# A change to a kernel

A Trainium2 kernel in raw Bass. Each change is traced through the code before it is run; then its result is given, and at the end why.

## The inputs

From the reference program:

~~~python
kernel_name = 'mk_adj_preln_d2_adj_r2_3a23d5'
_drawn_inputs = setup_inputs
def setup_inputs(seed: int=0):
    np.random.seed(seed)
    _w = jnp.asarray
    def _rec_inputs():
        import jax
        import jax.numpy as jnp
        _gk = jax.random.key(seed)
        x = -0.000929 + 1 * jax.random.normal(jax.random.fold_in(_gk, 1), (4096, 128), jnp.float32)
        _a = jax.random.bernoulli(jax.random.fold_in(_gk, 2), 0.00390625, (4096, 4096))
        _a = jnp.logical_or(_a, jnp.eye(4096, dtype=bool))
        _af = _a.astype(jnp.float32)
        adj = _af
        return (x, adj)
    x, adj = _rec_inputs()
    def _L0_gnn_setup():
        import jax, jax.numpy as jnp
        import numpy as np
        N, DIN, DOUT = (4096, 128, 128)
        NEG = -9000000000000000.0
        ALPHA = 0.2
        key = jax.random.key(seed)
        kx, ka, kw, ks, kr = jax.random.split(key, 5)
        X = jax.random.normal(kx, (N, DIN), dtype=jnp.float32)
        A = (jax.random.uniform(ka, (N, N)) < 0.01).astype(jnp.float32)
        A = A.at[jnp.arange(N), jnp.arange(N)].set(1.0)
        lim_w = float(np.sqrt(6.0 / (DIN + DOUT)))
        W = jax.random.uniform(kw, (DOUT, DIN), jnp.float32, -lim_w, lim_w)
        b = jnp.zeros((DOUT,), jnp.float32)
        lim_a = float(np.sqrt(6.0 / (DOUT + 1)))
        a_s = jax.random.uniform(ks, (DOUT, 1), jnp.float32, -lim_a, lim_a)
        a_r = jax.random.uniform(kr, (DOUT, 1), jnp.float32, -lim_a, lim_a)
        return {'X': X, 'A': A, 'W': W, 'b': b, 'a_s': a_s, 'a_r': a_r}
    _L0_gnn_all = _L0_gnn_setup()
    _L0_gnn_in = {k: v for k, v in _L0_gnn_all.items() if k in ('W', 'b', 'a_s', 'a_r')}
    del _L0_gnn_all
    def _L1_gnn_setup():
        import jax, jax.numpy as jnp
        import numpy as np
        N, D = (4096, 128)
        EDGE_PROB = 0.005
        COS_EPS = 1e-08
        key = jax.random.key(seed)
        kx, ka = jax.random.split(key)
        x = jax.random.normal(kx, (N, D), dtype=jnp.float32)
        adj = (jax.random.uniform(ka, (N, N)) < EDGE_PROB).astype(jnp.float32)
        return {'t': jnp.float32(0.0), 'x': x, 'adj': adj, 'alpha': jnp.float32(0.5), 'beta': jnp.float32(1.0)}
    _L1_gnn_all = _L1_gnn_setup()
    _L1_gnn_in = {k: v for k, v in _L1_gnn_all.items() if k in ('t', 'alpha', 'beta')}
    del _L1_gnn_all
    return {'x': x, 'adj': adj, 'L0_gnn_W': _L0_gnn_in['W'], 'L0_gnn_b': _L0_gnn_in['b'], 'L0_gnn_a_s': _L0_gnn_in['a_s'], 'L0_gnn_a_r': _L0_gnn_in['a_r'], 'L1_gnn_t': _L1_gnn_in['t'], 'L1_gnn_alpha': _L1_gnn_in['alpha'], 'L1_gnn_beta': _L1_gnn_in['beta']}
def setup_inputs(seed=0):
    import zlib
    import numpy as np
    out = dict(_drawn_inputs(seed))
    spreads = {'L0_gnn_b': (0.0, 0.1)}
    factors = {}
    for name, (base, spread) in spreads.items():
        noise = np.random.default_rng([zlib.crc32(name.encode()), seed]).standard_normal(out[name].shape)
        drawn = base * np.exp(spread * noise) if base else spread * noise
        out[name] = jnp.asarray(drawn.astype(out[name].dtype))
    for name, factor in factors.items():
        out[name] = (out[name] * factor).astype(out[name].dtype)
    return out
~~~

## The kernel

This version passes the check below. Parts that the changes do not touch are left out, as marked.

~~~python
from contextlib import ExitStack
import concourse.bass as bass
from concourse import mybir
ALU = mybir.AluOpType
ACT = mybir.ActivationFunctionType
F32 = mybir.dt.float32
F16 = mybir.dt.float16
BF16 = mybir.dt.bfloat16
U8 = mybir.dt.uint8
U16 = mybir.dt.uint16
AX = mybir.AxisListType
P = 128
SLOPE = 0.2
LN_EPS = 1e-5
COS_EPS = 1e-8
HN_SCALE = 256.0
DH_SCALE = 1024.0
H_SCALE = 64.0
EDGE = 4.0
Y_SCALE = 16.0
def gat_then_cosine_diffusion(nc, x, adjT, WT, params, out):
    N, D = x.shape
    T = N // P
    CW = 1024
    C = N // CW
    R = CW // P
    HW = CW // 2
    RH = R // 2
    A = D + 1
    BK = 3
    NT = C * T
    SLOTS = 4
    ASLOTS = 4
    TP = T // 2
    assert D == P and N == C * CW
    assert T * EDGE < 256
    def bank(r):
        return r // BK, (r % BK) * A
    BANKS = [(k, min(BK, R - BK * k)) for k in range((R + BK - 1) // BK)]
    def wait(engine, semaphore, value):
        if not (isinstance(value, int) and value <= 0):
            engine.wait_ge(semaphore, value)
    with ExitStack() as ctx:
        def sb(name, shape, dt=F32):
            return ctx.enter_context(nc.sbuf_tensor(name, shape, dt))
        def sem(name):
            return ctx.enter_context(nc.semaphore(name))
        adj8 = sb("adj8", [P, NT, CW], U8)
# ... lines 49 to 52 left out
        wt = sb("wt", [P, 2, CW])
# ... lines 54 to 64 left out
        dis = sb("dis", [P, T])
# ... lines 66 to 69 left out
        disd = sb("disd", [P, T])
# ... lines 71 to 76 left out
        def col(k):
            return sc[:, k:k + 1]
        def row(ap, t):
            return ap[:, bass.ds(t, 1), :].squeeze(1)
        def flat(ap):
            return ap.rearrange("p a b -> p (a b)")
        SHIFT = 16
# ... lines 84 to 96 left out
        wtr = wk[:, 4 * P + 8:4 * P + 8 + A]
        ws_sb = wk[:, 6 * P:7 * P]
        adj_pairs = flat(adj8[:, :, :]).bitcast(U16).rearrange("p (n i) -> p n i", i=HW)
        dh = flat(stage[:, :, :]).bitcast(F16).rearrange("p (t k d) -> p t k d", k=2, d=D)
        yp = flat(stage[:, 0:2, :]).bitcast(F16).rearrange("p (b k i) -> p b k i", b=2, k=2)
        fin = flat(stage[:, 2:4, :])[:, 0:R * A].rearrange("p (r a) -> p r a", a=A)
        hnT = flat(gbuf[:, :, :])[:, 0:N].bitcast(F16).rearrange("p (k i) -> p k i", k=2)
        hn = flat(degs[:, :, :]).bitcast(F32).rearrange("p (t d) -> p t d", d=D)
        tot = degb[:, :].bitcast(F32)[:, 0:A]
        a16 = flat(wt[:, :, :]).bitcast(BF16).rearrange("p (s i) -> p s i", s=2 * ASLOTS)
        hparts = wt[:, 1, :].bitcast(F16).rearrange("p (k t d) -> p k t d", k=2, d=D)
        ps = ctx.enter_context(nc.psum_tensor("ps", [P, 8, 512], F32))
        def area(k):
            return flat(ps[:, 2 * k:2 * k + 2, :])
        def first_bank(c):
            return 4 * (c % 2)
        def acc(fb, r, width):
            b, o = bank(r)
            return ps[:, fb + b, o:o + width]
        def accs(fb, k, n):
            return ps[:, fb + k, 0:n * A].rearrange("p (r a) -> p r a", a=A)
        THIRD_UNTIL = 14
        def buffers(n):
            return 3 if n < (C - 1) * T + THIRD_UNTIL else 2
        def weights(n):
            b = n % buffers(n)
            return wt3 if b == 2 else wt[:, b, :]
# ... lines 124 to 129 left out
        pow_done = sem("pow_done")
# ... lines 131 to 151 left out
        p_used = sem("p_used")
        count_step = sem("count_step")
        degb_ready = sem("degb_ready")
        deg_psum = sem("deg_psum")
        acc_free = sem("acc_free")
        h1_ready = sem("h1_ready")
        ssq_ready = sem("ssq_ready")
        dh_hi = sem("dh_hi")
        dh_lo = sem("dh_lo")
        a16_dve = sem("a16_dve")
        a16_act = sem("a16_act")
        a16_used = sem("a16_used")
        d_free = [sem(f"d_free{k}") for k in range(2)]
        d_step = sem("d_step")
        hn_ready = sem("hn_ready")
        hnT_psum = sem("hnT_psum")
        hnT_hi = sem("hnT_hi")
        hnT_lo = sem("hnT_lo")
        hp_hi = sem("hp_hi")
        hp_ready = sem("hp_ready")
        tot_psum = sem("tot_psum")
# ... lines 173 to 182 left out
        xt = x.rearrange("(t p) d -> p t d", p=P)
        ot = out.rearrange("(t p) d -> p t d", p=P)
        at = adjT.rearrange("(t p) (c i) -> c t p i", p=P, i=CW)
        POW_LN0 = [q + 1 for q in range(C)]
        def POW_DIS(c):
            return C + 2 * c + 1
        def POW_LN1(c):
            return C + 2 * c + 2
        POW_NORM = (3 * C + 1, 3 * C + 2)
        FIRST_GROUPS = [(hf, 2 * q + g) for q in range(T // (2 * ASLOTS)) for hf in range(2) for g in range(2)]
        FIRST_DONE = [ASLOTS * (1 + max(k for k, (h, _) in enumerate(FIRST_GROUPS) if h == hf)) for hf in range(2)]
        def last(c):
            return isinstance(c, int) and c == C - 1
        def a16_slot(c, hf, g, s, place):
            if place is None:
                return s, (2 * c + hf) * T + g * ASLOTS + s - (ASLOTS - 1)
            return (place % 2) * ASLOTS + s, (place - 2) * ASLOTS + s + 1
        H_BANK = (4, 4, 0, 4)
        G_PARTS = [(0, 2), (2, R)] + [(q * R, (q + 1) * R) for q in range(1, C)]
        block = ctx.enter_context(nc.Block())
        @block.sync
        def _(sp):
            sp.dma_start(par_sb, params).then_inc(w_loaded, 16)
            sp.dma_start(wtr[:, 0:D], WT).then_inc(w_loaded, 16)
            for q in range(C):
                sp.dma_start(res[:, q * R:(q + 1) * R, :], xt[:, q * R:(q + 1) * R, :]).then_inc(x_loaded[q], 16)
            def load(c, g, first):
                for s in range(SLOTS):
                    if not first:
                        sp.wait_ge(adj_kept, c * T + g * SLOTS + s - (SLOTS - 1))
                    sp.dma_start(stage[:, s, :], at[c, g * SLOTS + s]).then_inc(stage_loaded[s], 16)
# ... lines 214 to 225 left out
        def _(pool):
# ... lines 227 to 240 left out
            for k, (dst, src, w) in enumerate(asks):
                pool.wait_ge(pow_asked, k + 1)
                nc.gpsimd.tensor_tensor(dst[:, w], pow_in[:, src, w], half[:, w], ALU.pow).then_inc(pow_done, 1)
        @block.scalar
        def _(act):
            def normalize(dst, t):
                return nc.scalar.activation(dst, res[:, t, :], ACT.Relu, bias=nmr[:, t:t + 1], scale=rstd[:, t:t + 1])
            act.wait_ge(wprod_ready, 1)
            nc.scalar.activation(wtr[:, D:A], ps[:, 7, 128:129], ACT.Copy).then_inc(wprod_kept, 1)
            nc.scalar.activation(brow[:, D:A], ps[:, 7, 130:131], ACT.Copy).then_inc(wprod_kept, 1)
            nc.scalar.activation(col(C_BAS), ps[:, 7, 131:132], ACT.Copy).then_inc(wprod_kept, 1)
            nc.scalar.activation(ws_sb, ps[:, 7, 0:P], ACT.Copy).then_inc(wprod_kept, 1)
            nc.scalar.activation(col(C_EMA), alpha, ACT.Exp, scale=-1.0).then_inc(scal_ready, 1)
            def keep(g, slots=range(SLOTS)):
                for s in slots:
                    act.wait_ge(stage_loaded[s], 16 * g + 16)
                    nc.scalar.activation(adj8[:, g * SLOTS + s, :], stage[:, s, :], ACT.Copy,
                                         scale=EDGE).then_inc(adj_kept, 1)
            def norm0(q):
                act.wait_ge(nmr_ready, q + 1)
                for t in range(q * R, (q + 1) * R):
                    ins = normalize(h0[:, t, :], t)
                ins.then_inc(h0_ready[q], 1)
            def keep_h0T(q):
                act.wait_ge(h0T_psum, q + 1)
                nc.scalar.activation(h0T[:, q * CW:(q + 1) * CW], area(q % 2), ACT.Copy).then_inc(h0T_ready, 1)
            norm0(0)
            keep(0, (0,))
# ... lines 269 to 277 left out
            def c_exp(q):
                act.wait_ge(s_psum, q + 1)
                nc.scalar.activation(cb[:, q * CW:(q + 1) * CW], area(0 if q == 0 else 2), ACT.Exp, bias=col(C_MBS),
                                     scale=-(1 - SLOPE)).then_inc(c_raw, 1)
            GC = T // SLOTS
# ... lines 283 to 287 left out
            for q in range(1, C):
                with act.Fori(3 * q - 1, 3 * q + 2) as g:
                    keep(g)
                c_exp(q)
            def norm1(c, rows=range(R)):
                act.wait_ge(nmr_ready, 3 + c)
                for r in rows:
                    ins = normalize(h1[:, c * R + r, :], c * R + r)
                if R - 1 in rows:
                    ins.then_inc(h1_ready, 1)
            AHEAD = 5
            with act.Fori(3 * C - 1, GC + AHEAD) as g:
                keep(g)
            act.wait_ge(g_ready, len(G_PARTS))
            for c in range(C - 1):
                norm1(c)
                with act.Fori((c + 1) * GC + AHEAD, min((c + 2) * GC + AHEAD, C * GC - 1)) as g:
                    keep(g)
            act.wait_ge(p_used, (C - 1) * T + THIRD_UNTIL)
            keep(C * GC - 1)
            def dis_h(q, rows=range(R)):
                act.wait_ge(pow_done, POW_DIS(q))
                for r in rows:
                    t = q * R + r
                    ins = nc.scalar.activation(dh[:, t, 0, :], h1[:, t, :], ACT.Copy, scale=dis[:, t:t + 1])
                if R - 1 in rows:
                    ins.then_inc(dh_hi, 1)
            def squares(q):
                act.wait_ge(h1_ready, q + 1)
                if q >= 1:
                    act.wait_ge(ssq_ready, q)
                squared = area(1 if q < C - 1 else 2)
                for t in range(R):
                    ins = nc.scalar.activation(squared[:, t * D:(t + 1) * D], h1[:, q * R + t, :], ACT.Square,
                                               accum_out=ssq[:, q * R + t:q * R + t + 1])
                ins.then_inc(ssq_ready, 1)
            act.wait_ge(adj_kept, NT)
            for q in range(C - 1):
                dis_h(q)
            act.wait_ge(acc_free, C - 1)
            for q in range(C - 1):
                squares(q)
            def widen(c, hf, g, place=None):
                for s in range(ASLOTS // 2, ASLOTS):
                    slot, used = a16_slot(c, hf, g, s, place)
                    wait(act, a16_used, used)
                    nc.scalar.activation(a16[:, slot, :], adj8[:, c * T + g * ASLOTS + s, hf * HW:(hf + 1) * HW],
                                         ACT.Copy).then_inc(a16_act, 1)
            def make_hn(c, hf):
                for t in range(RH):
                    tile = c * R + hf * RH + t
                    ins = nc.scalar.activation(hn[:, t, :], row(h1, tile), ACT.Copy, scale=invn[:, bass.ds(tile, 1)])
                ins.then_inc(hn_ready, 1)
            def hnT_high(sub, hf):
                act.wait_ge(hnT_psum, sub)
                w = bass.ds((sub - 1) * HW, HW)
                nc.scalar.activation(hnT[:, 0, w], ps[:, 4 + hf, :], ACT.Copy).then_inc(hnT_hi, 1)
            def high_hp(c):
                nc.scalar.activation(hparts[:, 0, :, :], h1[:, bass.ds(c * R, R), :], ACT.Copy,
                                     scale=H_SCALE).then_inc(hp_hi, 1)
            def beside_diffusion(c, hf):
                widen(c, hf, 0)
                hnT_high(2 * c + hf, 1 - hf)
                for g in range(1, GC):
                    widen(c, hf, g)
                    if g == 3:
                        make_hn(c, hf)
                    if g == 4 and hf == 0:
                        high_hp(c - 1)
                    if g == 4 and hf == 1 and last(c):
                        high_hp(c)
            for place, (hf, g) in enumerate(FIRST_GROUPS):
                if place < 2:
                    act.wait_ge(p_used, NT - 1 + place)
                if place == 6:
                    norm1(C - 1, range(R // 2))
                if place == 7:
                    norm1(C - 1, range(R // 2, R))
                if place == 8:
                    act.wait_ge(h1_ready, C)
                    dis_h(C - 1, range(R // 2))
                if place == 9:
                    dis_h(C - 1, range(R // 2, R))
                if place == 10:
                    squares(C - 1)
                if place == 11:
                    act.wait_ge(pow_done, POW_NORM[0])
                    act.wait_ge(degb_ready, C)
                    make_hn(0, 0)
                widen(0, hf, g, place)
            hnT_high(1, 0)
            make_hn(0, 1)
            act.wait_ge(pow_done, POW_NORM[1])
            with act.Fori(1, C - 1) as c:
                beside_diffusion(c, 0)
                beside_diffusion(c, 1)
            beside_diffusion(C - 1, 0)
            beside_diffusion(C - 1, 1)
            hnT_high(2 * C, 1)
            def expo(n, par):
                act.wait_ge(z_ready, n + 1)
                nc.scalar.activation(area(par), area(par), ACT.Exp, bias=col(C_NB),
                                     scale=col(C_BSC)).then_inc(q_ready, 1)
            def y_high(n, par):
                act.wait_ge(y_ready, n + 1)
                wait(act, y_used, n - 1)
                nc.scalar.activation(yp[:, par, 0, :], wt[:, par, :], ACT.Copy,
                                     scale=Y_SCALE).then_inc(yhi_ready, 1)
            act.wait_ge(a16_used, 2 * NT)
            expo(0, 0)
            expo(1, 1)
            y_high(0, 0)
            expo(2, 0)
            y_high(1, 1)
            def keep_sums(c):
                wait(act, out_ready, c)
                for k, n in BANKS:
                    if k < len(BANKS) - 1:
                        act.wait_ge(sums_ready, c * (len(BANKS) - 1) + k + 1)
                    else:
                        act.wait_ge(y_used, (c + 1) * T)
                    nc.scalar.activation(fin[:, k * BK:k * BK + n, :], accs(4, k, n), ACT.Copy).then_inc(sums_kept, 1)
            for c in range(C):
                if c >= 1:
# ... lines 412 to 425 left out
        def _(pe):
# ... lines 427 to 431 left out
            def keep_clock(n):
                for _ in range(n):
                    pe.matmul(ps[:, 3, 0:P], ones16[:, :], ones16[:, :], start=True, stop=True)
            def turn_h0(q):
                pe.wait_ge(h0_ready[q], 1)
                if q >= 2:
                    pe.wait_ge(h0T_ready, q - 1)
                for t in range(R):
                    mm = pe.transpose(area(q % 2)[:, t * P:(t + 1) * P], h0[:, q * R + t, :], ident[:, :])
                mm.then_inc(h0T_psum, 1)
            def project(q):
                pe.wait_ge(h0T_ready, q + 1)
                if q == 0:
                    pe.wait_ge(wprod_kept, 4)
                if q == 2:
                    pe.wait_ge(h0T_ready, C)
                elif q >= 1:
                    pe.wait_ge(H_kept, (q + 1) // 2)
                for t in range(R):
                    mm = pe.matmul(acc(H_BANK[q], t, A), h0T[:, (q * R + t) * P:(q * R + t + 1) * P], wtr,
                                   start=True, stop=True)
                mm.then_inc(H_psum, 1)
            def scores(q, parts=range(CW // 512)):
                for f in parts:
                    mm = pe.matmul(ps[:, (0 if q == 0 else 4) + f, :], ws_sb,
                                   h0T[:, q * CW + f * 512:q * CW + (f + 1) * 512], start=True, stop=True)
                if CW // 512 - 1 in parts:
                    mm.then_inc(s_psum, 1)
            keep_clock(110)
            turn_h0(0)
# ... lines 462 to 477 left out
            def attend(c, k, k0=0):
                fb = first_bank(c)
                for t in (2 * k, 2 * k + 1):
                    n = c * T + t
                    pe.wait_ge(p_ready, 2 * k0 + n + 1)
                    for r in range(R):
                        mm = pe.matmul(acc(fb, r, A), weights(n)[:, r * P:(r + 1) * P], row(gbuf, 2 * k0 + t),
                                       start=t == 0 and isinstance(k0, int) and r % BK == 0, stop=False,
                                       skip_group_check=True)
                    mm.then_inc(p_used, 1)
            def attend_three(c, k, k0=0):
                for m in range(k, k + 3):
                    attend(c, m, k0)
            def degrees(c):
                pe.wait_ge(degb_ready, c + 1)
                for r in range(R):
                    mm = pe.matmul(ps[:, first_bank(c) + 3, r:r + 1], degb[:, r * P:(r + 1) * P], onesb[:, 0:1],
                                   start=r == 0, stop=r == R - 1, skip_group_check=True)
                mm.then_inc(deg_psum, 1)
            for c in range(C):
                if c == 0:
# ... lines 499 to 511 left out
                else:
                    if c == 1:
                        pe.wait_ge(c_raw, C)
                    else:
                        pe.wait_ge(acc_free, c - 1)
                    for k in range(4):
                        attend(c, k)
                        if k == 1:
                            degrees(c - 1)
                    done = 4
                    if c == C - 1:
                        attend_three(c, done)
                        done = THIRD_UNTIL // 2
                with pe.Fori(0, (TP - done) // 3) as kk:
                    attend_three(c, done, 3 * kk)
            degrees(C - 1)
            def diffuse(c, hf, t, place=None):
                s = t % ASLOTS
                if place is None:
                    slot, before = s, (2 * c + hf) * (T // 2) + (t - s) // 2
                else:
                    slot, before = (place % 2) * ASLOTS + s, place * (ASLOTS // 2)
                pe.wait_ge(a16_dve if s < ASLOTS // 2 else a16_act, before + s % (ASLOTS // 2) + 1)
                if t % R == 0:
                    pe.wait_ge(dh_lo, t // R + 1)
                for r in range(RH):
                    mm = pe.matmul(ps[:, 2 * hf + r // 2, (r % 2) * 2 * D:(r % 2 + 1) * 2 * D],
                                   a16[:, slot, r * P:(r + 1) * P], dh[:, t, :, :].rearrange("p k d -> p (k d)"),
                                   start=t == 0 and r % 2 == 0, stop=t == T - 1, skip_group_check=True)
                mm.then_inc(a16_used, 1)
            def turn_hn(c, hf):
                pe.wait_ge(hn_ready, 2 * c + hf + 1)
                for t in range(RH):
                    mm = pe.transpose(ps[:, 4 + hf, t * P:(t + 1) * P], hn[:, t, :], ident[:, :])
                mm.then_inc(hnT_psum, 1)
            def diffuse_half(c, hf):
                pe.wait_ge(d_free[hf], c)
                for t in range(T - ASLOTS):
                    diffuse(c, hf, t)
                turn_hn(c, hf)
                for t in range(T - ASLOTS, T):
                    diffuse(c, hf, t)
            pe.wait_ge(acc_free, C - 1)
            pe.wait_ge(ssq_ready, C - 1)
            for k, (hf, g) in enumerate(FIRST_GROUPS):
                for s in range(ASLOTS):
                    diffuse(0, hf, g * ASLOTS + s, k)
                if g == T // ASLOTS - 1:
                    turn_hn(0, hf)
            with pe.Fori(1, C) as c:
                diffuse_half(c, 0)
                diffuse_half(c, 1)
            def cosine(c, t, n, par):
                wait(pe, y_ready, n - 1)
                if isinstance(n, int) and n < 2:
                    pe.wait_ge(d_free[par], C)
                for a, b in ((0, 0), (0, 1), (1, 0)):
                    for f in range(CW // 512):
                        mm = pe.matmul(ps[:, 2 * par + f, :], hnT[:, a, bass.ds(t * P, P)],
                                       hnT[:, b, bass.ds(c * CW + f * 512, 512)],
                                       start=(a, b) == (0, 0), stop=a == 1, skip_group_check=True)
                mm.then_inc(z_ready, 1)
            def weigh(t, n, par, c=None):
                first, last = c is not None and t == 0, c is not None and t == T - 1
                pe.wait_ge(ylo_ready, n + 1)
                for r in range(R):
                    if first and r % BK == 0:
                        wait(pe, sums_kept, ((c - 1) * len(BANKS) + r // BK + 1) if c >= 1 else 0)
                    hi, lo = (yp[:, par, k, r * P:(r + 1) * P] for k in range(2))
                    pe.matmul(acc(4, r, A), hi, hp[:, t, 0:A], start=first and r % BK == 0, stop=False,
# ... lines 582 to 584 left out
                    if last and r % BK == BK - 1:
                        mm.then_inc(sums_ready, 1)
                mm.then_inc(y_used, 1)
            def sum_h1(tiles):
                for t in tiles:
                    pe.matmul(ps[:, 7, 0:A], ones16[:, :], hp[:, t, 0:A], start=(t == 0), stop=False,
                              skip_group_check=True)
                    mm = pe.matmul(ps[:, 7, 0:D], ones16[:, :], hp[:, t, A:A + D], start=False, stop=(t == T - 1),
                                   skip_group_check=True)
                if T - 1 in tiles:
                    mm.then_inc(tot_psum, 1)
            cosine(0, 0, 0, 0)
            pe.wait_ge(hp_ready, C)
            sum_h1(range(10))
            cosine(0, 1, 1, 1)
# ... lines 600 to 602 left out
            AHEAD = 3
# ... lines 604 to 620 left out
        def _(dve):
            class Chain:
                def __init__(self, semaphore, base=0):
                    self.semaphore, self.base, self.k = semaphore, base, 0
                def link(self, ins):
                    self.k += 1
                    ins.then_inc(self.semaphore, 1)
                    dve.wait_ge(self.semaphore, self.base + self.k)
            pro = Chain(dve_step)
            def row_stats(c, rows):
                for t in rows:
                    ins = nc.vector.bn_stats(bst[:, t, :], res[:, c * R + t, :])
                pro.link(ins)
            def ask_rstd(c, m=0):
                for t in range(R):
                    ins = nc.vector.bn_aggr(mv[:, m, t, :], bst[:, t, :])
                pro.link(ins)
                nc.vector.tensor_scalar(pow_in[:, 0, c * R:(c + 1) * R], mv[:, m, :, 1], LN_EPS, None,
                                        ALU.add).then_inc(pow_asked, 1)
            def statistics(c, m=0):
                row_stats(c, range(R))
                ask_rstd(c, m)
            def mean_shift(c, answer, m=0):
                dve.wait_ge(pow_done, answer)
                w = slice(c * R, (c + 1) * R)
                nc.vector.scalar_tensor_tensor(out=nmr[:, w], in0=mv[:, m, :, 0], scalar=-1.0, in1=rstd[:, w],
                                               op0=ALU.mult, op1=ALU.mult).then_inc(nmr_ready, 1)
            def center(q, m):
                w = slice(q * R, (q + 1) * R)
                pro.link(nc.vector.tensor_tensor(h0[:, w, :], res[:, w, :],
                                                 mv[:, m, :, 0:1].broadcast_to([P, R, D]), ALU.subtract))
            def norm0(q):
                dve.wait_ge(pow_done, POW_LN0[q])
                w = slice(q * R, (q + 1) * R)
                nc.vector.scalar_tensor_tensor(
                    out=h0[:, w, :], in0=h0[:, w, :], scalar=0.0, in1=rstd[:, w].unsqueeze(2).broadcast_to([P, R, D]),
                    op0=ALU.max, op1=ALU.mult).then_inc(h0_ready[q], 1)
            def keep_H(q):
                dve.wait_ge(H_psum, q + 1)
                for k, n in BANKS:
                    t0 = q * R + k * BK
                    ins = nc.vector.tensor_tensor(gbuf[:, t0:t0 + n, :], accs(H_BANK[q], k, n),
                                                  brow.unsqueeze(1).broadcast_to([P, n, A]), ALU.add)
                ins.then_inc(H_kept, 1)
# ... lines 665 to 696 left out
            def keep_last(k, n):
                t0 = (C - 1) * R + k * BK
                return nc.vector.tensor_tensor(gbuf[:, t0:t0 + n, 0:D], accs(H_BANK[-1], k, n)[:, :, 0:D],
                                               brow[:, 0:D].unsqueeze(1).broadcast_to([P, n, D]), ALU.add)
# ... lines 701 to 710 left out
            def scale_H(part):
                t0, t1 = G_PARTS[part]
                nc.vector.tensor_tensor(gbuf[:, t0:t1, 0:D], gbuf[:, t0:t1, 0:D],
                                        gj[:, t0:t1].unsqueeze(2).broadcast_to([P, t1 - t0, D]), ALU.mult)
                nc.vector.tensor_copy(gbuf[:, t0:t1, D], gj[:, t0:t1]).then_inc(g_ready, 1)
            def cap_c(q):
                dve.wait_ge(c_raw, q + 1)
                w = slice(q * CW, (q + 1) * CW)
                nc.vector.tensor_scalar(cb[:, w], cb[:, w], 1.0, None, ALU.min).then_inc(c_ready, 1)
            def edge_weights(c, t, t0=0):
                n = c * T + t
                dve.wait_ge(adj_kept, t0 + n + 1)
                wait(dve, p_used, t0 + n + 1 - buffers(n))
                nc.vector.scalar_tensor_tensor(out=weights(n), in0=cb[:, c * CW:(c + 1) * CW],
                                               scalar=vj[:, bass.ds(t0 + t, 1)], in1=row(adj8, t0 + n),
                                               op0=ALU.max, op1=ALU.mult).then_inc(p_ready, 1)
            def count_edges(c, k, k0=0):
                m = k0 + c * TP + k
                if isinstance(k0, int) and k == 0:
                    return
                if isinstance(k0, int) and k == 1:
                    wait(dve, degb_ready, c)
                    before = adj_pairs[:, 2 * m - 2:2 * m, :]
                else:
                    dve.wait_ge(count_step, m - 1)
                    before = degs[:, :, :]
                nc.vector.tensor_tensor(degs[:, :, :], before, adj_pairs[:, bass.ds(2 * m, 2), :],
                                        ALU.add).then_inc(count_step, 1)
            def sum_counts(c):
                dve.wait_ge(count_step, (c + 1) * TP - 1)
                wait(dve, deg_psum, c)
                even, odd = (degs[:, k, :].bitcast(U8) for k in range(2))
                nc.vector.tensor_tensor(degb[:, :], even, odd, ALU.add).then_inc(degb_ready, 1)
                dve.sem_inc(count_step, 1)
            def edge_pair(c, k, k0=0):
                edge_weights(c, 2 * k, 2 * k0)
                edge_weights(c, 2 * k + 1, 2 * k0)
                count_edges(c, k, k0)
            def edge_pairs(c, done, until=TP):
                with dve.Fori(0, (until - done) // 3) as kk:
                    for k in range(done, done + 3):
                        edge_pair(c, k, 3 * kk)
            def ask_dis(c):
                dve.wait_ge(deg_psum, c + 1)
                nc.vector.tensor_scalar(pow_in[:, 1, c * R:(c + 1) * R], ps[:, first_bank(c) + 3, 0:R], EDGE,
                                        1.0 / (EDGE * DH_SCALE ** 2), ALU.max, ALU.mult).then_inc(pow_asked, 1)
            def invert_den(c):
                dve.wait_ge(p_used, (c + 1) * T)
                for k, n in BANKS:
                    ins = nc.vector.reciprocal(rden[:, k * BK:k * BK + n], accs(first_bank(c), k, n)[:, :, D])
                pro.link(ins)
            def add_attention(c, rows):
                for r in rows:
                    dst = res[:, c * R + r, :]
                    ins = nc.vector.scalar_tensor_tensor(out=dst, in0=acc(first_bank(c), r, D), scalar=rden[:, r:r + 1],
                                                         in1=dst, op0=ALU.mult, op1=ALU.add)
                if R - 1 in rows:
                    ins.then_inc(acc_free, 1)
            def dis_h_low(q, rows=range(R)):
                dve.wait_ge(dh_hi, q + 1)
                for t in rows:
                    t += q * R
                    ins = nc.vector.scalar_tensor_tensor(out=dh[:, t, 1, :], in0=h1[:, t, :], scalar=dis[:, t:t + 1],
                                                         in1=dh[:, t, 0, :], op0=ALU.mult, op1=ALU.subtract)
                if R - 1 in rows:
                    ins.then_inc(dh_lo, 1)
# ... lines 777 to 792 left out
            for c in range(1, C):
# ... lines 794 to 803 left out
                ask_dis(c - 1)
                dve.wait_ge(acc_free, c)
                row_stats(c - 1, low)
                edge_pair(c, 4)
# ... lines 808 to 814 left out
                    edge_pairs(c, 7)
            edge_pairs(C - 1, THIRD_UNTIL // 2, 13)
            for k in (13, 14):
                for t in (2 * k, 2 * k + 1):
                    edge_weights(C - 1, t)
                    dis_h_low(0, range(2 * (t - 26), 2 * (t - 25)))
                count_edges(C - 1, k)
            edge_pair(C - 1, 15)
            sum_counts(C - 1)
            def widen(c, hf, g, place=None):
                for s in range(ASLOTS // 2):
                    slot, used = a16_slot(c, hf, g, s, place)
                    wait(dve, a16_used, used)
                    nc.vector.tensor_copy(a16[:, slot, :],
                                          adj8[:, c * T + g * ASLOTS + s, hf * HW:(hf + 1) * HW]).then_inc(a16_dve, 1)
            def take_diffusion(chain, c, hf, part):
                dve.wait_ge(a16_used, FIRST_DONE[hf] if isinstance(c, int) and c == 0 else (2 * c + hf + 1) * T)
                for r in range(RH):
                    tile = c * R + hf * RH + r
                    o = (r % 2) * 2 * D + part * D
                    ins = nc.vector.scalar_tensor_tensor(
                        out=row(res, tile), in0=ps[:, 2 * hf + r // 2, o:o + D], scalar=disd[:, bass.ds(tile, 1)],
                        in1=row(res, tile), op0=ALU.mult, op1=ALU.add)
                if part:
                    chain.link(ins)
                else:
                    ins.then_inc(d_free[hf], 1)
            def hnT_low(sub, hf):
                dve.wait_ge(hnT_hi, sub)
                w = bass.ds((sub - 1) * HW, HW)
                nc.vector.tensor_tensor(hnT[:, 1, w], ps[:, 4 + hf, :], hnT[:, 0, w], ALU.subtract).then_inc(hnT_lo, 1)
            def drop_h1(chain, c):
                w = bass.ds(c * R, R)
                chain.link(nc.vector.scalar_tensor_tensor(out=res[:, w, :], in0=h1[:, w, :], scalar=col(C_MSIG),
                                                          in1=res[:, w, :], op0=ALU.mult, op1=ALU.add))
            def split_h1(chain, c):
                w = bass.ds(c * R, R)
                dve.wait_ge(hp_hi, c + 1)
                chain.link(nc.vector.scalar_tensor_tensor(out=hparts[:, 1, :, :], in0=h1[:, w, :], scalar=H_SCALE,
                                                          in1=hparts[:, 0, :, :], op0=ALU.mult, op1=ALU.subtract))
            def place_hp(c):
                w = bass.ds(c * R, R)
                nc.vector.tensor_copy(hp[:, w, D], hcol[:, :])
                nc.vector.tensor_copy(hp[:, w, 0:D], hparts[:, 0, :, :])
                nc.vector.tensor_copy(hp[:, w, A:A + D], hparts[:, 1, :, :]).then_inc(hp_ready, 1)
            def beside_diffusion(chain, c, hf):
                sub = 2 * c + hf
                for g in range(T // ASLOTS):
                    widen(c, hf, g)
                    if g == 1:
                        hnT_low(sub, 1 - hf)
                    if g == 2:
                        take_diffusion(chain, c - 1 + hf, 1 - hf, 1)
                    if g == 3:
                        take_diffusion(chain, c - 1 + hf, 1 - hf, 0)
                    if g == 4 and hf == 0:
                        drop_h1(chain, c)
                    if g == 5 and (hf == 0 or last(c)):
                        split_h1(chain, c if hf else c - 1)
                    if g == 6 and (hf == 0 or last(c)):
                        place_hp(c if hf else c - 1)
            def ask_norms(which, w):
                dve.wait_ge(ssq_ready, C - 1 + which)
                nc.vector.tensor_scalar(pow_in[:, 2, w], ssq[:, w], COS_EPS ** 2, 1.0 / HN_SCALE ** 2,
                                        ALU.max, ALU.mult).then_inc(pow_asked, 1)
            for place, (hf, g) in enumerate(FIRST_GROUPS):
                if place < 2:
                    dve.wait_ge(p_used, NT - 1 + place)
                widen(0, hf, g, place)
                if place == 0:
                    dis_h_low(1)
                if place == 1:
                    invert_den(C - 1)
                    add_attention(C - 1, low)
                if place == 2:
                    ask_dis(C - 1)
                    add_attention(C - 1, high)
                if place == 3:
                    dve.wait_ge(acc_free, C)
                    row_stats(C - 1, range(R))
                if place == 4:
                    ask_rstd(C - 1)
                    ask_norms(0, slice(0, T - R))
                if place == 5:
                    dis_h_low(2, low)
                    mean_shift(C - 1, POW_LN1(C - 1))
                if place == 6:
                    dis_h_low(2, high)
                if place == 7:
                    pro.link(nc.vector.tensor_scalar(disd[:, :], dis[:, :], 1.0 / (EDGE * DH_SCALE ** 2), None,
                                                     ALU.mult))
                    drop_h1(pro, 0)
                if place == 9:
                    dis_h_low(C - 1)
                if place == 11:
                    ask_norms(1, slice(T - R, T))
            hnT_low(1, 0)
            take_diffusion(pro, 0, 0, 1)
            take_diffusion(pro, 0, 0, 0)
            with dve.Fori(1, C - 1) as c:
                chain = Chain(d_step, (c - 1) * 4)
                beside_diffusion(chain, c, 0)
                beside_diffusion(chain, c, 1)
            beside_diffusion(pro, C - 1, 0)
            beside_diffusion(pro, C - 1, 1)
# ... lines 920 to 922 left out
            def mask(n, par):
                dve.wait_ge(q_ready, n + 1)
                wait(dve, ylo_ready, n - 1)
                nc.vector.scalar_tensor_tensor(out=wt[:, par, :], in0=area(par), scalar=col(C_E0),
                                               in1=adj8[:, n, :], op0=ALU.subtract, op1=ALU.mult).then_inc(y_ready, 1)
            def y_low(n, par):
                dve.wait_ge(yhi_ready, n + 1)
                nc.vector.scalar_tensor_tensor(out=yp[:, par, 1, :], in0=wt[:, par, :], scalar=Y_SCALE,
                                               in1=yp[:, par, 0, :], op0=ALU.mult,
                                               op1=ALU.subtract).then_inc(ylo_ready, 1)
# ... lines 933 to 942 left out
            def add_tot(c, rows):
                dve.wait_ge(sums_kept, (c + 1) * len(BANKS))
                w = slice(rows[0], rows[-1] + 1)
                pro.link(nc.vector.tensor_tensor(fin[:, w, :], fin[:, w, :],
                                                 tot[:, :].unsqueeze(1).broadcast_to([P, len(rows), A]), ALU.add))
            def invert_sums():
                pro.link(nc.vector.reciprocal(rden[:, :], fin[:, :, D]))
                pro.link(nc.vector.tensor_scalar(rden[:, :], rden[:, :], col(C_SIG), None, ALU.mult))
            def finish(c, rows):
                for r in rows:
                    dst = res[:, c * R + r, :]
                    ins = nc.vector.scalar_tensor_tensor(out=dst, in0=fin[:, r, 0:D], scalar=rden[:, r:r + 1],
                                                         in1=dst, op0=ALU.mult, op1=ALU.add)
                if R - 1 in rows or c == C - 1:
                    ins.then_inc(out_ready, 1)
            def mask_pair(k):
                mask(2 * k + 1, 1)
                y_low(2 * k, 0)
                mask(2 * k + 2, 0)
                y_low(2 * k + 1, 1)
# ... lines 963 to 994 left out
def kernel(**inputs):
# ... lines 996 to 1002 left out
    W = _np.asarray(inputs["L0_gnn_W"])
# ... lines 1004 to 1012 left out
    args = [nc.dram_tensor(k, v.shape, _mybir.dt.from_np(v.dtype), kind="ExternalInput").ap()
            for k, v in arrays.items()]
    args.append(nc.dram_tensor("out", x.shape, _mybir.dt.from_np(x.dtype), kind="ExternalOutput").ap())
# ... lines 1016 to 1019 left out
~~~

## The check

Each version is built for the chip and then run in the instruction-level simulator with its race detector on. The run must end, and the outputs must be finite and agree with the reference within bounds. A version can fail by a data race, a semaphore race, a deadlock, NaN or inf, wrong values, a read of memory that it has not written, or a refusal by the build. The simulator fills memory that was never written with NaN and refuses most reads of bytes that still belong to an earlier tile.

## Change 1, to the kernel above

~~~diff
--- before.py
+++ after.py
@@ -8,6 +8,7 @@
 BF16 = mybir.dt.bfloat16
 U8 = mybir.dt.uint8
 U16 = mybir.dt.uint16
+F8 = mybir.dt.float8e5
 AX = mybir.AxisListType
 P = 128
 SLOPE = 0.2
@@ -17,6 +18,7 @@
 DH_SCALE = 1024.0
 H_SCALE = 64.0
 EDGE = 4.0
+EDGE_F8 = 2.0 ** -14
 Y_SCALE = 16.0
 def gat_then_cosine_diffusion(nc, x, adjT, WT, params, out):
     N, D = x.shape
@@ -30,7 +32,7 @@
     BK = 3
     NT = C * T
     SLOTS = 4
-    ASLOTS = 4
+    GROUP = 4
     TP = T // 2
     assert D == P and N == C * CW
     assert T * EDGE < 256
@@ -103,7 +105,6 @@
         hnT = flat(gbuf[:, :, :])[:, 0:N].bitcast(F16).rearrange("p (k i) -> p k i", k=2)
         hn = flat(degs[:, :, :]).bitcast(F32).rearrange("p (t d) -> p t d", d=D)
         tot = degb[:, :].bitcast(F32)[:, 0:A]
-        a16 = flat(wt[:, :, :]).bitcast(BF16).rearrange("p (s i) -> p s i", s=2 * ASLOTS)
         hparts = wt[:, 1, :].bitcast(F16).rearrange("p (k t d) -> p k t d", k=2, d=D)
         ps = ctx.enter_context(nc.psum_tensor("ps", [P, 8, 512], F32))
         def area(k):
@@ -158,9 +159,7 @@
         ssq_ready = sem("ssq_ready")
         dh_hi = sem("dh_hi")
         dh_lo = sem("dh_lo")
-        a16_dve = sem("a16_dve")
-        a16_act = sem("a16_act")
-        a16_used = sem("a16_used")
+        d_psum = [sem(f"d_psum{k}") for k in range(2)]
         d_free = [sem(f"d_free{k}") for k in range(2)]
         d_step = sem("d_step")
         hn_ready = sem("hn_ready")
@@ -189,14 +188,9 @@
         def POW_LN1(c):
             return C + 2 * c + 2
         POW_NORM = (3 * C + 1, 3 * C + 2)
-        FIRST_GROUPS = [(hf, 2 * q + g) for q in range(T // (2 * ASLOTS)) for hf in range(2) for g in range(2)]
-        FIRST_DONE = [ASLOTS * (1 + max(k for k, (h, _) in enumerate(FIRST_GROUPS) if h == hf)) for hf in range(2)]
+        FIRST_GROUPS = [(hf, 2 * q + g) for q in range(T // (2 * GROUP)) for hf in range(2) for g in range(2)]
         def last(c):
             return isinstance(c, int) and c == C - 1
-        def a16_slot(c, hf, g, s, place):
-            if place is None:
-                return s, (2 * c + hf) * T + g * ASLOTS + s - (ASLOTS - 1)
-            return (place % 2) * ASLOTS + s, (place - 2) * ASLOTS + s + 1
         H_BANK = (4, 4, 0, 4)
         G_PARTS = [(0, 2), (2, R)] + [(q * R, (q + 1) * R) for q in range(1, C)]
         block = ctx.enter_context(nc.Block())
@@ -327,12 +321,6 @@
             act.wait_ge(acc_free, C - 1)
             for q in range(C - 1):
                 squares(q)
-            def widen(c, hf, g, place=None):
-                for s in range(ASLOTS // 2, ASLOTS):
-                    slot, used = a16_slot(c, hf, g, s, place)
-                    wait(act, a16_used, used)
-                    nc.scalar.activation(a16[:, slot, :], adj8[:, c * T + g * ASLOTS + s, hf * HW:(hf + 1) * HW],
-                                         ACT.Copy).then_inc(a16_act, 1)
             def make_hn(c, hf):
                 for t in range(RH):
                     tile = c * R + hf * RH + t
@@ -346,35 +334,19 @@
                 nc.scalar.activation(hparts[:, 0, :, :], h1[:, bass.ds(c * R, R), :], ACT.Copy,
                                      scale=H_SCALE).then_inc(hp_hi, 1)
             def beside_diffusion(c, hf):
-                widen(c, hf, 0)
                 hnT_high(2 * c + hf, 1 - hf)
-                for g in range(1, GC):
-                    widen(c, hf, g)
-                    if g == 3:
-                        make_hn(c, hf)
-                    if g == 4 and hf == 0:
-                        high_hp(c - 1)
-                    if g == 4 and hf == 1 and last(c):
-                        high_hp(c)
-            for place, (hf, g) in enumerate(FIRST_GROUPS):
-                if place < 2:
-                    act.wait_ge(p_used, NT - 1 + place)
-                if place == 6:
-                    norm1(C - 1, range(R // 2))
-                if place == 7:
-                    norm1(C - 1, range(R // 2, R))
-                if place == 8:
-                    act.wait_ge(h1_ready, C)
-                    dis_h(C - 1, range(R // 2))
-                if place == 9:
-                    dis_h(C - 1, range(R // 2, R))
-                if place == 10:
-                    squares(C - 1)
-                if place == 11:
-                    act.wait_ge(pow_done, POW_NORM[0])
-                    act.wait_ge(degb_ready, C)
-                    make_hn(0, 0)
-                widen(0, hf, g, place)
+                make_hn(c, hf)
+                if hf == 0:
+                    high_hp(c - 1)
+                if hf == 1 and last(c):
+                    high_hp(c)
+            norm1(C - 1)
+            act.wait_ge(h1_ready, C)
+            dis_h(C - 1)
+            squares(C - 1)
+            act.wait_ge(pow_done, POW_NORM[0])
+            act.wait_ge(degb_ready, C)
+            make_hn(0, 0)
             hnT_high(1, 0)
             make_hn(0, 1)
             act.wait_ge(pow_done, POW_NORM[1])
@@ -393,7 +365,6 @@
                 wait(act, y_used, n - 1)
                 nc.scalar.activation(yp[:, par, 0, :], wt[:, par, :], ACT.Copy,
                                      scale=Y_SCALE).then_inc(yhi_ready, 1)
-            act.wait_ge(a16_used, 2 * NT)
             expo(0, 0)
             expo(1, 1)
             y_high(0, 0)
@@ -525,20 +496,16 @@
                 with pe.Fori(0, (TP - done) // 3) as kk:
                     attend_three(c, done, 3 * kk)
             degrees(C - 1)
-            def diffuse(c, hf, t, place=None):
-                s = t % ASLOTS
-                if place is None:
-                    slot, before = s, (2 * c + hf) * (T // 2) + (t - s) // 2
-                else:
-                    slot, before = (place % 2) * ASLOTS + s, place * (ASLOTS // 2)
-                pe.wait_ge(a16_dve if s < ASLOTS // 2 else a16_act, before + s % (ASLOTS // 2) + 1)
+            def diffuse(c, hf, t):
                 if t % R == 0:
                     pe.wait_ge(dh_lo, t // R + 1)
+                edges = adj8[:, c * T + t, hf * HW:(hf + 1) * HW].bitcast(F8)
                 for r in range(RH):
                     mm = pe.matmul(ps[:, 2 * hf + r // 2, (r % 2) * 2 * D:(r % 2 + 1) * 2 * D],
-                                   a16[:, slot, r * P:(r + 1) * P], dh[:, t, :, :].rearrange("p k d -> p (k d)"),
+                                   edges[:, r * P:(r + 1) * P], dh[:, t, :, :].rearrange("p k d -> p (k d)"),
                                    start=t == 0 and r % 2 == 0, stop=t == T - 1, skip_group_check=True)
-                mm.then_inc(a16_used, 1)
+                if t == T - 1:
+                    mm.then_inc(d_psum[hf], 1)
             def turn_hn(c, hf):
                 pe.wait_ge(hn_ready, 2 * c + hf + 1)
                 for t in range(RH):
@@ -546,19 +513,19 @@
                 mm.then_inc(hnT_psum, 1)
             def diffuse_half(c, hf):
                 pe.wait_ge(d_free[hf], c)
-                for t in range(T - ASLOTS):
+                for t in range(T - GROUP):
                     diffuse(c, hf, t)
                 turn_hn(c, hf)
-                for t in range(T - ASLOTS, T):
+                for t in range(T - GROUP, T):
                     diffuse(c, hf, t)
             pe.wait_ge(acc_free, C - 1)
             pe.wait_ge(ssq_ready, C - 1)
-            for k, (hf, g) in enumerate(FIRST_GROUPS):
-                for s in range(ASLOTS):
-                    diffuse(0, hf, g * ASLOTS + s, k)
-                if g == T // ASLOTS - 1:
+            for hf, g in FIRST_GROUPS:
+                for t in range(g * GROUP, (g + 1) * GROUP):
+                    diffuse(0, hf, t)
+                if g == T // GROUP - 1:
                     turn_hn(0, hf)
-            with pe.Fori(1, C) as c:
+            for c in range(1, C):
                 diffuse_half(c, 0)
                 diffuse_half(c, 1)
             def cosine(c, t, n, par):
@@ -821,14 +788,8 @@
                 count_edges(C - 1, k)
             edge_pair(C - 1, 15)
             sum_counts(C - 1)
-            def widen(c, hf, g, place=None):
-                for s in range(ASLOTS // 2):
-                    slot, used = a16_slot(c, hf, g, s, place)
-                    wait(dve, a16_used, used)
-                    nc.vector.tensor_copy(a16[:, slot, :],
-                                          adj8[:, c * T + g * ASLOTS + s, hf * HW:(hf + 1) * HW]).then_inc(a16_dve, 1)
             def take_diffusion(chain, c, hf, part):
-                dve.wait_ge(a16_used, FIRST_DONE[hf] if isinstance(c, int) and c == 0 else (2 * c + hf + 1) * T)
+                dve.wait_ge(d_psum[hf], c + 1)
                 for r in range(RH):
                     tile = c * R + hf * RH + r
                     o = (r % 2) * 2 * D + part * D
@@ -859,55 +820,34 @@
                 nc.vector.tensor_copy(hp[:, w, A:A + D], hparts[:, 1, :, :]).then_inc(hp_ready, 1)
             def beside_diffusion(chain, c, hf):
                 sub = 2 * c + hf
-                for g in range(T // ASLOTS):
-                    widen(c, hf, g)
-                    if g == 1:
-                        hnT_low(sub, 1 - hf)
-                    if g == 2:
-                        take_diffusion(chain, c - 1 + hf, 1 - hf, 1)
-                    if g == 3:
-                        take_diffusion(chain, c - 1 + hf, 1 - hf, 0)
-                    if g == 4 and hf == 0:
-                        drop_h1(chain, c)
-                    if g == 5 and (hf == 0 or last(c)):
-                        split_h1(chain, c if hf else c - 1)
-                    if g == 6 and (hf == 0 or last(c)):
-                        place_hp(c if hf else c - 1)
+                hnT_low(sub, 1 - hf)
+                take_diffusion(chain, c - 1 + hf, 1 - hf, 1)
+                take_diffusion(chain, c - 1 + hf, 1 - hf, 0)
+                if hf == 0:
+                    drop_h1(chain, c)
+                if hf == 0 or last(c):
+                    split_h1(chain, c if hf else c - 1)
+                    place_hp(c if hf else c - 1)
             def ask_norms(which, w):
                 dve.wait_ge(ssq_ready, C - 1 + which)
                 nc.vector.tensor_scalar(pow_in[:, 2, w], ssq[:, w], COS_EPS ** 2, 1.0 / HN_SCALE ** 2,
                                         ALU.max, ALU.mult).then_inc(pow_asked, 1)
-            for place, (hf, g) in enumerate(FIRST_GROUPS):
-                if place < 2:
-                    dve.wait_ge(p_used, NT - 1 + place)
-                widen(0, hf, g, place)
-                if place == 0:
-                    dis_h_low(1)
-                if place == 1:
-                    invert_den(C - 1)
-                    add_attention(C - 1, low)
-                if place == 2:
-                    ask_dis(C - 1)
-                    add_attention(C - 1, high)
-                if place == 3:
-                    dve.wait_ge(acc_free, C)
-                    row_stats(C - 1, range(R))
-                if place == 4:
-                    ask_rstd(C - 1)
-                    ask_norms(0, slice(0, T - R))
-                if place == 5:
-                    dis_h_low(2, low)
-                    mean_shift(C - 1, POW_LN1(C - 1))
-                if place == 6:
-                    dis_h_low(2, high)
-                if place == 7:
-                    pro.link(nc.vector.tensor_scalar(disd[:, :], dis[:, :], 1.0 / (EDGE * DH_SCALE ** 2), None,
-                                                     ALU.mult))
-                    drop_h1(pro, 0)
-                if place == 9:
-                    dis_h_low(C - 1)
-                if place == 11:
-                    ask_norms(1, slice(T - R, T))
+            dis_h_low(1)
+            invert_den(C - 1)
+            add_attention(C - 1, low)
+            ask_dis(C - 1)
+            add_attention(C - 1, high)
+            dve.wait_ge(acc_free, C)
+            row_stats(C - 1, range(R))
+            ask_rstd(C - 1)
+            ask_norms(0, slice(0, T - R))
+            dis_h_low(2, low)
+            mean_shift(C - 1, POW_LN1(C - 1))
+            dis_h_low(2, high)
+            pro.link(nc.vector.tensor_scalar(disd[:, :], dis[:, :], 1.0 / (EDGE_F8 * DH_SCALE ** 2), None, ALU.mult))
+            drop_h1(pro, 0)
+            dis_h_low(C - 1)
+            ask_norms(1, slice(T - R, T))
             hnT_low(1, 0)
             take_diffusion(pro, 0, 0, 1)
             take_diffusion(pro, 0, 0, 0)
~~~

### Trace

1. Hunks in order.
- `F8`, `EDGE_F8 = 2.0 ** -14` added; `ASLOTS` becomes `GROUP`.
- The `a16` view of `wt` goes; `hparts` on `wt[:, 1, :]` stays.
- `a16_dve`, `a16_act`, `a16_used` go; `d_psum[0..1]` arrive. `FIRST_DONE` and `a16_slot` go.
- ACT: `widen` goes; `beside_diffusion` and the first-group work become straight lines; the `p_used` waits and the `a16_used` wait of `2 * NT` go.
- PE: `diffuse` reads `adj8` as F8; `d_psum[hf]` is incremented at `t == T - 1`; the `c` loop is unrolled.
- DVE: `widen` goes; `take_diffusion` waits on `d_psum`; straight-line order; `disd` uses `EDGE_F8`.

2. Numbers: N=4096, T=32, CW=1024, C=4, R=8, HW=512, RH=4, NT=128. `adj8` holds 0 or 4, since `keep` scales by `EDGE`. Is the byte 0x04, as an e5m2 value, 2^-14? The exponent field is 00001 and the mantissa 00, so the value is 2^(1-15) = 2^-14, a normal number. `disd` divides by `EDGE_F8 * DH_SCALE ** 2`, while `ask_dis` still divides by `EDGE` for the counts, which still come from the integer bytes. The scale agrees.

3. The new operand. `adj8[:, c * T + t, hf * HW:(hf + 1) * HW].bitcast(F8)` is [128, 512] at one byte per element; each stationary slice is 128 columns at an aligned byte. The moving side is fp16, 256 columns, inside one bank. The earlier stationary was bf16 against the same fp16, so mixed 16-bit types were already in use; for fp8 with fp16 the Trainium skill does not say. No printed line makes this illegal.

4. Who orders PE's read of `adj8` after ACT's `keep`? PE waits `dh_lo` at t=0; `dis_h_low(0)` waits `dh_hi`; `dis_h(0)` follows `act.wait_ge(adj_kept, NT)`. Closed.

5. `d_psum` counts. Half hf finishes c=0 at its g=7, t=31, giving 1; each later c adds one. `take_diffusion(0,0)` waits `d_psum[0] >= 1`; inside the loop at hf=0 it takes (c-1, 1) and waits `c`; at hf=1 it takes (c, 0) and waits `c + 1`. After C=4 all match. PE re-enters banks 2hf and 2hf+1 only after `d_free[hf] >= c`, incremented by part 0 after part 1.

6. Is there a cycle? At c=1: PE (1,0) needs `d_free[0] >= 1` from `take_diffusion(pro, 0, 0, 0)`, whose `d_psum[0]` is already posted. Its `turn_hn` needs `hn_ready` 3, from ACT `make_hn(1,0)` after `hnT_high(2,1)`, which waits `hnT_psum` 2 from `turn_hn(0,1)`. DVE waits `hnT_hi` 2, `d_psum[1]` 1, then `hp_hi` 1 from `high_hp(0)`. All are satisfiable. At c=3, hf=1: `hnT_high(7,0)` needs `turn_hn(3,0)`; `high_hp(3)` gives `hp_hi` 4 for `split_h1(3)`. The `d_step` links per iteration are take, drop, split, take: 4, matching `(c - 1) * 4`. No hang.

7. The straight-line prologue. DVE: `dis_h_low(1)` needs `dh_hi` 2; `invert_den(3)` waits `p_used` 128; ask order stays dis(3), rstd(3), norms 0, norms 1. ACT: `norm1(3)` waits `nmr_ready` 6 from `mean_shift(3, ...)`; DVE reaches it once `dis_h_low(2, low)` has `dh_hi` 3, produced earlier on ACT. `squares(3)` gives `ssq_ready` 4 for `ask_norms(1, ...)`. No cycle. `disd` reads `dis` after `pow_done` reached `POW_LN1(3)`, which exceeds `POW_DIS(3)`.

8. PSUM banks 4 and 5. `turn_hn(c, 1)` overwrites bank 5, last read by `hnT_low(2c, 1)` in DVE's `beside_diffusion(c, 0)`. PE waits `d_free[1] >= c`, posted after that read in DVE's strict FIFO. `turn_hn(c, 0)` waits `d_free[0] >= c`, posted after `hnT_low(2c-1, 0)`. Closed. `hn` is a single buffer; `make_hn(c, hf)` follows `hnT_psum >= 2c+hf`, i.e. the previous transposes.

9. The removed waits and `wt`. Does `high_hp(0)` write `wt[:, 1]` while `attend` still reads it? It follows `hnT_psum >= 2` from PE, whose matmuls complete in program order after all `attend` calls. Ordered.

10. `hparts` is one buffer, refilled per c. ACT `high_hp(c)` writes `hparts[:, 0, :, :]`. DVE `split_h1` reads part 0 and writes part 1; `place_hp` reads both and increments `hp_ready`. What makes ACT's next refill wait for DVE's reads? Formerly ACT's `widen` waited `a16_used`: before `high_hp(1)` it needed PE's use of tiles of (2,0), which needed `a16_dve` from DVE copies queued after `place_hp(0)`. Both waits are deleted.

11. Second refill, by hand. ACT loop c=2, hf=0: `hnT_high(4, 1)` waits `hnT_psum >= 4`; `make_hn(2, 0)` has no wait; `high_hp(1)` has no wait. `hnT_psum` 4 comes from `turn_hn(1, 1)`. PE's waits up to there: `d_free[0] >= 1`, `hn_ready` 3, `d_free[1] >= 1`, `hn_ready` 4, and `dh_lo`, long satisfied. `d_free[1]` reaches 1 in DVE's `beside_diffusion(chain, 1, 0)` at `take_diffusion(chain, 0, 1, 0)`. After that in the same call come `drop_h1(chain, 1)`, `split_h1(chain, 0)` and `place_hp(0)`. So the last DVE event in ACT's past precedes `split_h1(0)`.

12. Is there another DVE-to-ACT edge? `hp_ready` is waited only by PE, with `pe.wait_ge(hp_ready, C)` before `sum_h1`, much later. The `hp_hi` wait runs from ACT to DVE. `d_step` is DVE's own. `hn_ready` comes from ACT. So ACT's write of `hparts[:, 0]` in `high_hp(1)` and DVE's reads of those bytes in `split_h1(0)` and `place_hp(0)` have no ordering chain.

13. The same holds later. `high_hp(2)` follows `turn_hn(2,1)`, gated by `d_free[1] >= 2`, before `split_h1(1)`. `high_hp(3)` follows `hnT_psum >= 7` from `turn_hn(3,0)`, gated by `d_free[0] >= 3` from DVE's `beside_diffusion(2, 1)`, before `split_h1(2)`/`place_hp(2)` in `beside_diffusion(3, 0)`.

14. Would the accesses overlap in time? PE runs 28 tiles of 4 matmuls between the `d_free` wait and `turn_hn`, ample for DVE's short sequence, so values would probably stay right. That is timing and not order; a detector working from semaphore order should report it.

15. Tail. `expo` waits `z_ready`, after PE's whole diffusion, so dropping the `a16_used` wait is harmless; `y_high` reaches `stage` bytes only after PE finished with `dh`. `mask(1, 1)`, the first to write `wt[:, 1]`, waits `q_ready` 2, which comes through `z_ready` from PE's `cosine(0, 1, 1, 1)`, after `pe.wait_ge(hp_ready, C)`, so after DVE's reads of `hparts`. What `hp` shares is in lines left out (kernel), as are parts of take_sums and weigh; nothing rests on them.

16. Weighing: scaling, counts, banks and progress hold. The one fault is the lost write-after-read order on `hparts` between ACT's `high_hp(c)` and DVE's `split_h1(c-1)`/`place_hp(c-1)`, first met at `high_hp(1)`. The forecast is a data race; a pass would need a detector that looks only at actual overlap.

Verdict before the run: it fails with a data race (chance of passing: 22 in 100).

### Result

The version failed with a data race.

~~~text
RaceCondition: Single-core race (core 0)
WRITE(wt) without proper synchronization with prior op READ(wt) which is DVE instruction #484, but this WRITE is only synchronized with DVE instructions through #480.
Prior Instruction I-6837 : DVE TensorCopy out=[dt.float16@cbuf_set:R[DVE_tmp_6840][[8256, 128], [257, 8], [1, 128]]] in=[dt.float16@wt_set+2048:[[4096, 128], [1, 1024]]] 
Current Instruction I-813 : ACT Activation out=[dt.float16@wt_set+2048:[[4096, 128], [1, 1024]]] in=[dt.float32@cbuf_set:R[Activation_tmp_811][[4128, 128], [1, 1024]], 0, 64, 0] func=ActivationFunctionType.Copy  update:S[hp_hi]++1
~~~

## Trying a fix

Step 10 names the fault and step 11 recounts it: the WRITE is ACT `high_hp`'s of `wt` (I-813, on `hparts` part 0), the prior READ is `place_hp`'s TensorCopy (I-6837, DVE instruction #484), and #480 is as far as ACT's waits reach. `high_hp(c)` must wait for `hp_ready` at `c`.

~~~diff
--- before.py
+++ after.py
@@ -332,4 +332,5 @@
                 nc.scalar.activation(hnT[:, 0, w], ps[:, 4 + hf, :], ACT.Copy).then_inc(hnT_hi, 1)
             def high_hp(c):
+                wait(act, hp_ready, c)
                 nc.scalar.activation(hparts[:, 0, :, :], h1[:, bass.ds(c * R, R), :], ACT.Copy,
                                      scale=H_SCALE).then_inc(hp_hi, 1)
~~~

`place_hp(c - 1)` posts count `c` after the reads of `hparts`, so all three refills are ordered. No cycle appears: `place_hp(c - 1)` needs `hp_hi` only at `c`, from the previous `high_hp`, and ACT posts the `hnT_hi` it needs before the new wait. The remaining risks are a register-held wait for 0 in the loop's first pass and a fault that the race hid; both look small beside the closed order. Chance of passing: 86 in 100.

The patched version passed the check.

The pass confirms the missing edge as the only fault the check saw; it was not run on a chip. The patch cures it: ACT now waits for DVE's reads before each refill. `hp_ready` also covers `place_hp`'s copy of part 1, which the refill leaves alone, a slight excess of order. The change's direct `adj8` read stays. The wait for 0 in the loop's first pass did no harm.

## Why change 1 failed

The deciding rule is that a write must be ordered after earlier reads of the same bytes. The Trainium skill's architecture page calls unsynchronized concurrent access to the same memory a real hazard. Before the change, ACT's `wait(act, a16_used, used)` and PE's wait on `a16_dve` together carried that order. On a chip nothing orders the pair, but 112 matmuls separate the `d_free` wait from `turn_hn`; whether bytes are ever spoiled is not run.

The trace in hindsight. Steps 10 to 12 decided it, and they hold: one buffer, the deleted waits, and a last ordered DVE event that comes before the reads. Step 12's claim about who waits on `hp_ready` covers printed lines only, and step 7's `nmr_ready` count of 6 includes increments in left-out lines. Step 14's "ample" is an estimate, not run. Step 3's doubt, fp8 stationary with fp16 moving, is settled for the build and simulator: the patched version passed there, with the new scaling and without the `a16_used` waits.

To carry over. When a change deletes semaphore waits, as here with a staging buffer, list every other buffer that the same engines share, and check that each write is still ordered, directly or through a chain of waits, after the other engines' last reads of the bytes that it overwrites, and not only after an event queued before those reads.
